# A change to a kernel

A Trainium2 kernel in Tile. Each change is traced through the code before it is run; then its result is given, and at the end why.

## The inputs

From the reference program:

~~~python
kernel_name = 'mk_sandwich_d1_jaxref_r8_cf1b76'
~~~

The reference program's inputs, by name, type and shape:

~~~text
L0_attn_x: float32 [16, 256, 256]
L0_attn_W_Q: float32 [16, 256, 128]
L0_attn_W_K: float32 [16, 256, 128]
L0_attn_W_V: float32 [16, 256, 128]
L0_attn_W_O: float32 [16, 128, 256]
L0_attn_b_Q: float32 [16, 128]
L0_attn_b_K: float32 [16, 128]
L0_attn_b_V: float32 [16, 128]
L0_attn_b_O: float32 [256]
L0_ffn_gate_W_packed: int32 [2048, 128]
L0_ffn_gate_scales: float32 [2048, 8]
L0_ffn_up_W_packed: int32 [2048, 128]
L0_ffn_up_scales: float32 [2048, 8]
L0_ffn_down_W_packed: int32 [256, 1024]
L0_ffn_down_scales: float32 [256, 64]
~~~

## The kernel

This version passes the check below.

~~~python
import math
from collections import deque
from contextlib import ExitStack
import concourse.bass as bass
import concourse.tile as tile
from concourse import mybir
from concourse._compat import with_exitstack
from concourse.masks import make_identity
F32 = mybir.dt.float32
F32R = mybir.dt.float32r
I32 = mybir.dt.int32
AF = mybir.ActivationFunctionType
ALU = mybir.AluOpType
B, S, D, H, E, FF = 16, 256, 256, 16, 128, 2048
P = 128
NT = B * S
TB = 512
NBLK = NT // TB
NG = 8
BIG = 1.0e30
EPS = 1e-5
@with_exitstack
def kernel_body(
    ctx: ExitStack,
    tc: tile.TileContext,
    x: bass.AP,
    wq: bass.AP,
    wk: bass.AP,
    wv: bass.AP,
    wo: bass.AP,
    bq: bass.AP,
    bk: bass.AP,
    bv: bass.AP,
    bo: bass.AP,
    gp: bass.AP,
    gs: bass.AP,
    up: bass.AP,
    us: bass.AP,
    dp: bass.AP,
    ds: bass.AP,
    out: bass.AP,
):
    nc = tc.nc
    qscale = -1.0 / math.sqrt(E)
    const = ctx.enter_context(tc.tile_pool(name="const", bufs=1))
    wp = ctx.enter_context(tc.tile_pool(name="w", bufs=2))
    work = ctx.enter_context(tc.tile_pool(name="work", bufs=2))
    small = ctx.enter_context(tc.tile_pool(name="small", bufs=3))
    dram = ctx.enter_context(tc.tile_pool(name="dram", bufs=1, space=bass.MemoryType.DRAM))
    ps = ctx.enter_context(tc.tile_pool(name="ps", bufs=1, space=bass.MemoryType.PSUM))
    def f(ap):
        return ap.bitcast(F32)
    ident = const.tile([P, P], F32, name="ident")
    make_identity(nc, ident)
    mask = const.tile([P, 2 * P], F32, name="mask")
    nc.gpsimd.memset(mask, 0.0)
    nc.gpsimd.affine_select(
        out=mask[:, P:], in_=mask[:, P:], pattern=[[-1, P]],
        compare_op=ALU.is_ge, fill=BIG, base=0, channel_multiplier=1,
    )
    mhalf = const.tile([P, 4], F32, name="mhalf")
    nc.gpsimd.memset(mhalf, -0.5)
    bqk = const.tile([P, 3, H], F32, name="bqk")
    bqs = const.tile([P, H], F32, name="bqs")
    bob = const.tile([P, D], F32, name="bob")
    x1d = dram.tile([NT, D], F32, name="x1d")
    XT = {}
    ready = set()
    urgent, idle = deque(), deque()
    turn = [0]
    marks = {}
    lag = [0]
    def front(ins):
        marks.setdefault(ins.ins.engine, deque(maxlen=2)).append(ins.ins)
    def step(jobs):
        while jobs:
            with ExitStack() as behind:
                for m in marks.values():
                    behind.enter_context(tc.issue_after(m[lag[0]]))
                try:
                    next(jobs[0])
                    return
                except StopIteration:
                    jobs.popleft()
    def tick(every=2, often=1):
        turn[0] += 1
        for _ in range(often):
            step(urgent)
        if turn[0] % every == 0:
            step(idle)
    def finish(jobs):
        while jobs:
            step(jobs)
    def await_(found, key):
        while key not in found:
            step(urgent if urgent else idle)
    def half(t, b, hf):
        r = b * TB + hf * S
        return t[r : r + S, :].rearrange("(t p) d -> p t d", p=P)
    pow_ins = []
    def ln_stats(srcs):
        n = len(srcs)
        st = small.tile([P, 4, 6], F32, tag="st", name="st")
        mv = small.tile([P, 4, 2], F32, tag="mv", name="mv")
        rs = small.tile([P, 4], F32, tag="rs", name="rs")
        for t in range(n):
            nc.vector.bn_stats(st[:, t, :], srcs[t])
        for t in range(n):
            nc.vector.bn_aggr(mv[:, t, :], st[:, t, :])
        nc.vector.tensor_scalar(rs[:, :n], mv[:, :n, 1], EPS, None, ALU.add)
        pow_ins[:] = [nc.gpsimd.tensor_tensor(rs[:, :n], rs[:, :n], mhalf[:, :n], ALU.pow)]
        return mv, rs
    def pairs_of_h(ap, out):
        return ap.rearrange("p (two h) -> p two h" if out else "p (h two) -> p two h", two=2)
    def ln_apply(dst, src, mv, rs, t):
        return nc.vector.tensor_scalar(dst, src, mv[:, t, 0:1], rs[:, t : t + 1], ALU.subtract, ALU.mult)
    def ln_shift(mv, rs, n):
        nb = small.tile([P, 4], F32, tag="nb", name="nb")
        nc.vector.scalar_tensor_tensor(nb[:, :n], mv[:, :n, 0], -1.0, rs[:, :n], ALU.mult, ALU.mult)
        return nb
    def ln_apply_act(dst, src, nb, rs, t):
        nc.scalar.activation(dst, src, AF.Identity, bias=nb[:, t : t + 1], scale=rs[:, t : t + 1])
    def x_load(src, b, hf):
        xs = work.tile([P, 2, D], F32, tag="xs", name="xs", bufs=4)
        nc.sync.dma_start(xs, half(src, b, hf))
        return xs
    def wide(name):
        return work.tile([P, 4, D], F32, tag="wide", name=name, bufs=4)
    def spread(hop, tr):
        to = hop.rearrange("(k j) a n -> a j k n", k=4)
        for a in range(4):
            nc.sync.dma_start(to[a], tr[32 * a : 32 * (a + 1)])
    def turn_tokens(hop, xn):
        tr = wide("xtr").rearrange("p a b -> p (a b)").rearrange("p (k m i) -> p k m i", k=4, m=8)
        for kt in range(2):
            nc.vector.transpose(
                tr[:, :, 4 * kt : 4 * kt + 4, :].rearrange("p k t i -> p t k i"),
                xn[:, :, kt * P : (kt + 1) * P].rearrange("p t (k j) -> p t k j", k=4),
            )
            yield
        spread(hop, tr.rearrange("p k m i -> p k (m i)"))
        yield
    def split_tokens(key, hop):
        xr = wide("xr")
        nc.sync.dma_start(xr, hop)
        xr = xr.rearrange("p a (m i) -> p m a i", m=8)
        for _ in range(5):
            yield
        xt = work.tile([P, 2, 2, TB], F32R, tag="xT", name="xT", bufs=4)
        for kt in range(2):
            src = xr[:, 4 * kt : 4 * kt + 4]
            hi, lo = (xt[:, h, kt, :].rearrange("p (t a i) -> p t a i", t=4, a=4) for h in range(2))
            nc.scalar.copy(hi, src)
            yield
            nc.gpsimd.tensor_tensor(lo, src, f(hi), ALU.subtract)
            yield
        XT[key] = xt
        ready.add(key)
    def ln1(b):
        xs = [x_load(x, b, hf) for hf in range(2)]
        yield
        yield
        mv, rs = ln_stats([xs[hf][:, t, :] for hf in range(2) for t in range(2)])
        yield
        yield
        yield
        xn = wide("xn")
        for t in range(4):
            ln_apply(xn[:, t, :], xs[t // 2][:, t % 2, :], mv, rs, t)
            yield
        hop = dram.tile([P, 4, 2 * P], F32, tag="xhop", name="xhop", bufs=2)
        yield from turn_tokens(hop, xn)
        yield from split_tokens((1, b), hop)
    def to_xT(b, hf, xn, tag):
        tp = ps.tile([P, 2, S], F32, tag=tag, name="tpx")
        for kt in range(2):
            for t in range(2):
                nc.tensor.transpose(
                    tp[:, kt, t * P : (t + 1) * P], xn[:, t, kt * P : (kt + 1) * P], ident
                )
        if hf == 0:
            XT[1, b] = work.tile([P, 2, 2, TB], F32R, tag="xT", name="xT", bufs=4)
        cols = slice(hf * S, (hf + 1) * S)
        hi, lo = XT[1, b][:, 0, :, cols], XT[1, b][:, 1, :, cols]
        nc.scalar.copy(hi, tp)
        return nc.vector.tensor_tensor(lo, tp, f(hi), ALU.subtract)
    def ln1_now(b):
        xs = [x_load(x, b, hf) for hf in range(2)]
        yield
        mvrs = [ln_stats([xs[hf][:, t, :] for t in range(2)]) for hf in range(2)]
        front(pow_ins[0])
        xn = wide("xn")
        for hf in range(2):
            for t in range(2):
                front(ln_apply(xn[:, 2 * hf + t, :], xs[hf][:, t, :], *mvrs[hf], t))
        w_split(0, "k")
        for hf in range(2):
            front(to_xT(b, hf, xn[:, 2 * hf : 2 * hf + 2, :], ("pk", "pq")[hf]))
        ready.add((1, b))
    W = {}
    RAW = {}
    WD = {}
    def w_raw(g, n):
        src = {"q": wq, "k": wk, "v": wv, "o": wo}[n]
        raw = work.tile([P, 512], F32, tag="raw", name=f"raw{n}", bufs=5)
        nc.sync.dma_start(raw, src[g])
        RAW[g, n] = raw
    def w_tile(n):
        return wp.tile([P, 2, 512], F32R, tag=f"w{n}", name=f"w{n}", bufs=2)
    def w_split(p, n):
        raw = RAW.pop((p, n))
        w = w_tile(n)
        c = qscale if n == "q" else 1.0
        nc.scalar.activation(w[:, 0], raw, AF.Copy, scale=c)
        if n in "vo":
            nc.gpsimd.tensor_tensor(w[:, 1], raw, f(w[:, 0]), ALU.subtract)
        else:
            nc.vector.scalar_tensor_tensor(w[:, 1], raw, c, f(w[:, 0]), ALU.mult, ALU.subtract)
        WD[p, n] = dram.tile([P, 2, 512], F32, name=f"w{n}{p}")
        nc.sync.dma_start(WD[p, n], f(w))
        if p + 1 < NG:
            w_raw(p + 1, n)
        W[p, n] = w.rearrange("p s (k c) -> p s k c", k=2)
    def split(p, n):
        w_split(p, n)
        yield
    def w_get(p, n):
        if p < NG:
            urgent.append(split(p, n))
        elif p < len(pairs):
            w = w_tile(n)
            nc.sync.dma_start(f(w), WD[p % NG, n])
            W[p, n] = w.rearrange("p s (k c) -> p s k c", k=2)
    MOVING_LAST = ((0, 0), (1, 0), (0, 1))
    STATIONARY_LAST = ((0, 0), (0, 1), (1, 0))
    def mm3(o, terms, passes=STATIONARY_LAST, start=True, stop=True, shared=False):
        todo = [(lhs(a), rhs(c)) for lhs, rhs in terms for a, c in passes]
        for i, (lhs, rhs) in enumerate(todo):
            nc.tensor.matmul(
                o, lhs, rhs, start=start and i == 0, stop=stop and i == len(todo) - 1, skip_group_check=shared
            )
    units = [(b, g, j) for b in range(NBLK) for g in range(NG) for j in range(2)]
    N = len(units)
    pairs = [(b, g) for b in range(NBLK) for g in range(NG)]
    Q, K, V, PR, PT, PH, Z, PO = {}, {}, {}, {}, {}, {}, {}, {}
    def st_qk(i):
        b, g, j = units[i]
        h = 2 * g + j
        await_(ready, (1, b))
        await_(W, (i // 2, "k"))
        await_(W, (i // 2, "q"))
        xt = XT[1, b]
        wk_, wq_ = W[i // 2, "k"], W[i // 2, "q"]
        cols = slice(j * E, (j + 1) * E)
        pk = ps.tile([P, TB], F32, tag="pk", name="pk")
        mm3(pk, [(lambda a, kt=kt: wk_[:, a, kt, cols], lambda c, kt=kt: xt[:, c, kt, :]) for kt in range(2)], MOVING_LAST)
        kh = work.tile([P, TB], F32R, tag="kh", name="kh")
        kl = work.tile([P, TB], F32R, tag="kl", name="kl")
        kr = work.tile([P, 2, P], F32, tag="kr", name="kr")
        bias = bqk[:, 1, h : h + 1]
        nc.scalar.activation(kh, pk, AF.Identity, bias=bias)
        nc.scalar.activation(kr, pk.rearrange("p (a c) -> p a c", a=2)[:, :, 0:P], AF.Identity, bias=bias)
        nc.vector.scalar_tensor_tensor(kl, pk, bias, f(kh), ALU.add, ALU.subtract)
        K[i] = (kh, kl, kr)
        pq = ps.tile([P, TB], F32, tag="pq", name="pq")
        mm3(pq, [(lambda a, kt=kt: wq_[:, a, kt, cols], lambda c, kt=kt: xt[:, c, kt, :]) for kt in range(2)], MOVING_LAST)
        qh = work.tile([P, 2, P], F32R, tag="qh", name="qh")
        ql = work.tile([P, 2, P], F32R, tag="ql", name="ql")
        qr = work.tile([P, 2, P], F32, tag="qr", name="qr")
        bias = bqs[:, h : h + 1]
        pq2 = pq.rearrange("p (a c) -> p a c", a=2)
        nc.scalar.activation(qh, pq2[:, :, P:], AF.Identity, bias=bias)
        front(nc.scalar.activation(qr, pq2[:, :, 0:P], AF.Identity, bias=bias))
        front(nc.vector.scalar_tensor_tensor(ql, pq2[:, :, P:], bias, f(qh), ALU.add, ALU.subtract))
        Q[i] = (qh, ql, qr)
    def st_v(p, hf):
        await_(W, (p, "v"))
        xt, w = XT[1, pairs[p][0]], W[p, "v"]
        pv = ps.tile([P, 2, 2 * E], F32, tag="pv", name="pv")
        for bi in range(2):
            tok = slice(bi * S + hf * P, bi * S + hf * P + P)
            mm3(pv[:, bi, :], [(lambda a, kt=kt: xt[:, a, kt, tok], lambda c, kt=kt: w[:, c, kt, :]) for kt in range(2)])
        if hf == 0:
            vh = work.tile([P, 2, 2 * E], F32R, tag="vh", name="vh")
            vl = work.tile([P, 2, 2 * E], F32R, tag="vl", name="vl")
            front(nc.scalar.copy(vh, pv))
            front(nc.vector.tensor_tensor(vl, pv, f(vh), ALU.subtract))
            V[p] = [vh, vl, None]
        else:
            vr = work.tile([P, 2, 2 * E], F32, tag="vr", name="vr")
            front(nc.scalar.copy(vr, pv))
            V[p][2] = vr
    def st_s(u):
        qh, ql, qr = Q.pop(u)
        kh, kl, kr = K.pop(u)
        pr = work.tile([P, 3, 2, P], F32, tag="pr", name="pr")
        mn = small.tile([P, 2, 2], F32, tag="mn", name="mn")
        sm = small.tile([P, 2, 2], F32, tag="sm", name="sm")
        rc = small.tile([P, 2, 2], F32, tag="rc", name="rc")
        for bi in range(2):
            sc = ps.tile([P, 3 * P], F32, tag="sc", name="sc", bufs=2)
            ks = slice(bi * S, (bi + 1) * S)
            nc.tensor.matmul(sc[:, 0:P], qr[:, bi, :], kr[:, bi, :], start=True, stop=True)
            mm3(sc[:, P:], [(lambda a: (qh, ql)[a][:, bi, :], lambda c: (kh, kl)[c][:, ks])])
            for q, cs in ((0, slice(0, P)), (1, slice(P, 3 * P))):
                nc.vector.tensor_tensor_reduce(
                    sc[:, cs], sc[:, cs], mask[:, 2 * P - (cs.stop - cs.start) :], scale=1.0, scalar=3.0e38,
                    op0=ALU.add, op1=ALU.min, accum_out=mn[:, bi, q : q + 1],
                )
            scb = sc.rearrange("p (a c) -> p a c", a=3)
            parts = ((0, slice(0, 1)), (1, slice(1, 3)))
            for q, cs in parts:
                front(
                    nc.scalar.activation(
                        pr[:, cs, bi, :], scb[:, cs, :], AF.Exp, bias=mn[:, bi, q : q + 1], scale=-1.0,
                        accum_out=sm[:, bi, q : q + 1],
                    )
                )
            front(nc.vector.reciprocal(rc[:, bi, :], sm[:, bi, :]))
            for q, cs in parts:
                nc.gpsimd.tensor_scalar(
                    pr[:, cs, bi, :], pr[:, cs, bi, :], rc[:, bi, q : q + 1], 1.0, ALU.mult, ALU.mult
                )
        PR[u] = pr
    def st_t(u):
        pr = PR.pop(u)
        tr = work.tile([P, 4, 6, 32], F32, tag="tr", name="tr")
        front(
            nc.vector.transpose(
                tr.rearrange("p k m i -> p m k i"), pr.rearrange("p c b (k j) -> p (c b) k j", k=4)
            )
        )
        hop = dram.tile([P, 4, 6 * 32], F32, tag="hop", name="hop", bufs=3)
        spread(hop, tr.rearrange("p k m i -> p k (m i)"))
        pt = work.tile([P, 4, 6, 32], F32, tag="pt", name="pt")
        nc.sync.dma_start(pt.rearrange("p a m i -> p a (m i)"), hop)
        PT[u] = pt
    def st_p(u):
        pt = PT.pop(u).rearrange("p a m i -> p m a i")
        ph = work.tile([P, 2, 2, P], F32R, tag="ph", name="ph")
        pl = work.tile([P, 2, 2, P], F32R, tag="pl", name="pl")
        pd = work.tile([P, 2, P], F32, tag="pd", name="pd")
        four = [t.rearrange("p c b (a i) -> p (c b) a i", a=4) for t in (ph, pl)]
        front(nc.scalar.copy(four[0], pt[:, 0:4]))
        nc.gpsimd.tensor_tensor(four[1], pt[:, 0:4], f(four[0]), ALU.subtract)
        front(nc.scalar.copy(pd.rearrange("p b (a i) -> p b a i", a=4), pt[:, 4:6]))
        PH[u] = (ph, pl, pd)
    def st_z(u):
        b, g, j = units[u]
        ph, pl, pd = PH.pop(u)
        vh, vl, vr = V[u // 2]
        e = slice(j * E, (j + 1) * E)
        pz = ps.tile([P, TB], F32, tag="pz", name="pz")
        for bi in range(2):
            o = pz[:, bi * S : (bi + 1) * S]
            mm3(o, [(lambda a: (vh, vl)[a][:, bi, e], lambda c: (ph, pl)[c][:, :, bi, :])], MOVING_LAST, stop=False)
            nc.tensor.matmul(o[:, P:], vr[:, bi, e], pd[:, bi, :], start=False, stop=True)
        zh = work.tile([P, TB], F32R, tag="zh", name="zh", bufs=3)
        zl = work.tile([P, TB], F32R, tag="zl", name="zl", bufs=3)
        bias = bqk[:, 2, 2 * g + j : 2 * g + j + 1]
        front(nc.scalar.activation(zh, pz, AF.Identity, bias=bias))
        front(nc.vector.scalar_tensor_tensor(zl, pz, bias, f(zh), ALU.add, ALU.subtract))
        Z[u] = (zh, zl)
    def st_o(p, half):
        b, g = pairs[p]
        await_(W, (p, "o"))
        w = W[p, "o"]
        z = [Z[2 * p + j] for j in range(2)]
        if g == 0:
            PO[b, half] = ps.tile([P, 2, D], F32, tag=f"po{half}", name="po")
        po = PO[b, half]
        for t in range(2):
            tok = slice((2 * half + t) * P, (2 * half + t + 1) * P)
            mm3(
                po[:, t, :], [(lambda a, j=j: z[j][a][:, tok], lambda c, j=j: w[:, c, j, :]) for j in range(2)],
                start=g == 0 and t == 0, stop=g == NG - 1, shared=True,
            )
        if g == NG - 1:
            if half == 0:
                PO[b] = wide("att")
            a = PO[b][:, 2 * half : 2 * half + 2, :]
            front(nc.vector.tensor_tensor(a, po, bob.unsqueeze(1).to_broadcast([P, 2, D]), ALU.add))
            if half == 1:
                urgent.append(mid(b, PO.pop(b)))
    HOP2 = {}
    def mid(b, att):
        a = [att[:, t, :] for t in range(4)]
        xs = [x_load(x, b, hf) for hf in range(2)]
        xt = [xs[t // 2][:, t % 2, :] for t in range(4)]
        mv, rs = ln_stats(a)
        yield
        yield
        for t in range(4):
            ln_apply(a[t], a[t], mv, rs, t)
            yield
            if t % 2:
                hf = t // 2
                nc.gpsimd.tensor_tensor(xs[hf], xs[hf], att[:, 2 * hf : 2 * hf + 2, :], ALU.add)
                nc.sync.dma_start(half(x1d, b, hf), xs[hf])
                yield
        mv, rs = ln_stats(xt)
        yield
        yield
        xn = wide("xn")
        for t in range(4):
            ln_apply(pairs_of_h(xn[:, t, :], True), pairs_of_h(xt[t], False), mv, rs, t)
            yield
        HOP2[b] = dram.tile([P, 4, 2 * P], F32, name=f"xhop{b}")
        yield from turn_tokens(HOP2[b], xn)
        ready.add((0, b))
    FW = {}
    FD = {}
    FSRC = {"g": (gp, gs), "u": (up, us), "d": (dp, ds)}
    def f_tile(n):
        return wp.tile([P, 2, 2, 256], F32R, tag=f"f{n}", name=f"w{n}", bufs=2)
    def f_make(g, n):
        psrc, ssrc = FSRC[n]
        def temp(dtype, name):
            return work.tile([P, 2, 256], dtype, tag="raw", name=name, bufs=5)
        ld = temp(F32, "ld")
        pk, sc = ld[:, 0, :].bitcast(I32), ld[:, 1, :]
        nc.sync.dma_start(pk, psrc[g])
        nc.sync.dma_start(sc, ssrc[g].unsqueeze(1).to_broadcast([8, 16, 256]))
        yield
        yield
        c, sg, t, v = temp(I32, "codes"), temp(F32, "sg"), temp(F32, "t"), temp(F32, "v")
        nc.vector.tensor_scalar(c[:, 0, :], pk, 15, None, ALU.bitwise_and)
        nc.vector.tensor_scalar(c[:, 1, :], pk, 4, 15, ALU.arith_shift_right, ALU.bitwise_and)
        nc.vector.tensor_scalar(sg, c, 8.0, -2.0, ALU.is_ge, ALU.mult)
        yield
        nc.vector.tensor_scalar(c, c, 7, None, ALU.bitwise_and)
        nc.vector.tensor_scalar(t, c, 4.0, 0.5, ALU.max, ALU.mult)
        yield
        nc.vector.scalar_tensor_tensor(v, c, 0.5, t, ALU.mult, ALU.add)
        nc.vector.tensor_scalar(t, c, 6.0, 8.0, ALU.max, ALU.subtract)
        nc.gpsimd.tensor_tensor(v, v, t, ALU.add)
        yield
        yield
        nc.vector.scalar_tensor_tensor(v, sg, 1.0, v, ALU.add, ALU.mult)
        nc.gpsimd.tensor_tensor(v, v, sc.unsqueeze(1).to_broadcast([P, 2, 256]), ALU.mult)
        yield
        yield
        w = f_tile(n)
        nc.scalar.copy(w[:, 0], v)
        nc.gpsimd.tensor_tensor(w[:, 1], v, f(w[:, 0]), ALU.subtract)
        FD[g, n] = dram.tile([P, 2, 2, 256], F32, name=f"f{n}{g}")
        nc.sync.dma_start(FD[g, n], f(w))
        FW[0, g, n] = w
        yield
    def f_get(sb, g, n):
        if sb == 0:
            idle.append(f_make(g, n))
        elif sb < NBLK // 2:
            w = f_tile(n)
            nc.sync.dma_start(f(w), FD[g, n])
            FW[sb, g, n] = w
    I = {}
    def st_gu(q, c):
        sb, g, bb = parts[q]
        b = 2 * sb + bb
        await_(ready, (2, b))
        for n in "gu":
            await_(FW, (sb, g, n))
        xt = XT[2, b]
        wg, wu = FW[sb, g, "g"], FW[sb, g, "u"]
        cols = slice(c * P, (c + 1) * P)
        pg = ps.tile([P, TB], F32, tag=("pk", "pq")[c], name="pg")
        mm3(pg, [(lambda a, kt=kt: wg[:, a, kt, cols], lambda s, kt=kt: xt[:, s, kt, :]) for kt in range(2)], MOVING_LAST)
        pu = ps.tile([P, TB], F32, tag="sc", name="pu", bufs=2)
        mm3(pu, [(lambda a, kt=kt: wu[:, a, kt, cols], lambda s, kt=kt: xt[:, s, kt, :]) for kt in range(2)], MOVING_LAST)
        ge = work.tile([P, TB], F32, tag="kh", name="ge")
        nc.scalar.activation(ge, pg, AF.Gelu_apprx_tanh)
        it = work.tile([P, TB], F32, tag="kl", name="it")
        nc.vector.tensor_tensor(it, pu, ge, ALU.mult)
        th, tl, bufs = (("zh", "zl", 3), ("ph", "pl", 2))[c]
        ih = work.tile([P, TB], F32R, tag=th, name="ih", bufs=bufs)
        il = work.tile([P, TB], F32R, tag=tl, name="il", bufs=bufs)
        front(nc.scalar.copy(ih, it))
        front(nc.vector.tensor_tensor(il, it, f(ih), ALU.subtract))
        I[q, c] = (ih, il)
    ACC = {}
    X1 = {}
    def st_d(q, halves, cs=(0, 1)):
        sb, g, bb = parts[q]
        b = 2 * sb + bb
        await_(FW, (sb, g, "d"))
        w = FW[sb, g, "d"]
        i = [I[q, c] for c in range(2)]
        for c in cs if len(cs) == 1 else ((0, 1),):
            c = (c,) if isinstance(c, int) else c
            for half in halves:
                if g == 0 and 0 in c:
                    ACC[b, half] = ps.tile([P, 2, D], F32, tag=(("po0", "po1"), ("pv", "pz"))[bb][half], name="pd")
                po = ACC[b, half]
                for t in range(2):
                    n = 2 * half + t
                    tok = slice(n * P, (n + 1) * P)
                    mm3(
                        po[:, t, :], [(lambda a, k=k: i[k][a][:, tok], lambda s, k=k: w[:, s, k, :]) for k in c],
                        start=g == 0 and t == 0 and 0 in c, stop=g == NG - 1 and 1 in c, shared=True,
                    )
                if g == NG - 1 and 1 in c:
                    a = work.tile([P, 2, D], F32, tag="fa", name="fa")
                    front(nc.vector.tensor_copy(a, po))
                    urgent.append(end(b, half, a))
    def end(b, half, a):
        r = b * TB + half * S
        xs = X1[b][half]
        mv, rs = ln_stats([a[:, t, :] for t in range(2)])
        yield
        yield
        nb = ln_shift(mv, rs, 2)
        for t in range(2):
            ln_apply_act(a[:, t, :], a[:, t, :], nb, rs, t)
        (nc.vector if b == NBLK - 1 else nc.gpsimd).tensor_tensor(xs, xs, a, ALU.add)
        nc.sync.dma_start(out[r : r + S, :].rearrange("(t p) d -> p t d", p=P), xs)
        yield
    def scale_bias():
        nc.gpsimd.tensor_scalar(bqs, bqk[:, 0, :], qscale, 1.0, ALU.mult, ALU.mult)
        yield
    first = ln1_now(0)
    next(first)
    for n in "kqvo":
        w_raw(0, n)
    nc.sync.dma_start(bqk[:, 0, :], bq)
    nc.sync.dma_start(bqk[:, 1, :], bk)
    nc.sync.dma_start(bqk[:, 2, :], bv)
    nc.sync.dma_start(bob, bo.unsqueeze(0).to_broadcast([P, D]))
    warm = ps.tile([P, 4, P], F32, tag="pz", name="warm")
    for n in range(24):
        nc.tensor.transpose(warm[:, n % 4, :], ident, ident)
    urgent.append(first)
    finish(urgent)
    urgent.append(scale_bias())
    for n in "qv":
        urgent.append(split(0, n))
    finish(urgent)
    for n in "kq":
        w_get(1, n)
    w_get(0, "o")
    w_get(1, "v")
    for i in range(-3, N + 1):
        p = i // 2
        odd = i % 2 == 1
        if p >= 0:
            if not odd and p < len(pairs):
                b, g = pairs[p]
                if g == 1 and b + 1 < NBLK:
                    urgent.append(ln1(b + 1))
                if b == NBLK - 1 and 1 <= g < 4:
                    f_get(0, 0, "gud"[g - 1])
                if b == NBLK - 1 and 4 <= g < 6:
                    urgent.append(split_tokens((2, g - 4), HOP2[g - 4]))
                for n in "kqv":
                    w_get(p + 2, n)
            if odd:
                w_get(p + 1, "o")
        if 0 <= i + 2 < N:
            st_s(i + 2)
            tick()
        fills = [None, None]
        if not odd and p - 1 >= 0:
            fills = [lambda hf=hf: st_o(p - 1, hf) for hf in range(2)]
        if odd and 0 <= p + 1 < len(pairs):
            fills = [lambda hf=hf: st_v(p + 1, hf) for hf in range(2)]
        if fills[0]:
            fills[0]()
            tick()
        if 0 <= i < N:
            st_z(i)
            tick()
        if i + 3 < N:
            st_qk(i + 3)
            tick()
            tick()
        if fills[1]:
            fills[1]()
            tick()
        if 0 <= i + 2 < N:
            st_t(i + 2)
        if 0 <= i + 1 < N:
            st_p(i + 1)
            tick()
    parts = [(sb, g, bb) for sb in range(NBLK // 2) for g in range(NG) for bb in range(2)]
    lag[0] = -1
    for q in range(len(parts) + 1):
        stages = []
        if q < len(parts):
            sb, g, bb = parts[q]
            if bb == 0:
                if g + 1 < NG:
                    for n in "gud":
                        f_get(sb, g + 1, n)
                else:
                    for n in "gud":
                        f_get(sb + 1, 0, n)
            if g == 3 and sb + 1 < NBLK // 2:
                b = 2 * sb + 2 + bb
                await_(ready, (0, b))
                urgent.append(split_tokens((2, b), HOP2[b]))
            if g == NG - 2:
                b = 2 * sb + bb
                X1[b] = [x_load(x1d, b, hf) for hf in range(2)]
            stages.extend((st_gu, (q, c)) for c in range(2))
        if 0 < q < len(parts):
            stages.extend((st_d, (q - 1, (hf,))) for hf in range(2))
            stages = [stages[n] for n in (0, 2, 1, 3)]
        elif q > 0:
            stages.extend((st_d, (q - 1, (0, 1), (c,))) for c in range(2))
        for st, args in stages:
            st(*args)
            tick(1, 2 if q < 2 or q >= len(parts) - 2 else 1)
    finish(urgent)
_OUTS = [((NT, D), "float32")]
def kernel(**inputs):
    import numpy as np
    import concourse.bacc as bacc
    from concourse.bass_utils import run_bass_kernel_spmd
    a = {n.removeprefix("L0_"): np.asarray(v) for n, v in inputs.items()}
    def heads(w):
        return w.reshape(NG, 2, 2, P, E).transpose(0, 3, 2, 1, 4).reshape(NG, P, 512)
    def rows(w):
        return w.reshape(NG, P, 2, P).transpose(0, 3, 2, 1).reshape(NG, P, 256)
    def row_scales(s):
        return s.reshape(NG, P, 2, 8).transpose(0, 3, 2, 1).reshape(NG, 8, 256)
    laid = {
        "x": a["attn_x"].reshape(NT, D),
        "wq": heads(a["attn_W_Q"]),
        "wk": heads(a["attn_W_K"]),
        "wv": heads(a["attn_W_V"]),
        "wo": a["attn_W_O"].reshape(NG, 2, E, D).transpose(0, 2, 1, 3).reshape(NG, P, 512),
        "bq": a["attn_b_Q"].T,
        "bk": a["attn_b_K"].T,
        "bv": a["attn_b_V"].T,
        "bo": a["attn_b_O"],
        "gp": rows(a["ffn_gate_W_packed"]),
        "gs": row_scales(a["ffn_gate_scales"]),
        "up": rows(a["ffn_up_W_packed"]),
        "us": row_scales(a["ffn_up_scales"]),
        "dp": a["ffn_down_W_packed"].reshape(D, NG, P).transpose(1, 2, 0),
        "ds": a["ffn_down_scales"].reshape(D, NG, 8).transpose(1, 2, 0),
    }
    nc = bacc.Bacc("TRN2", target_bir_lowering=False, num_devices=1, dynamic_dma_scratch_size=1024)
    arrays, args = {}, []
    for name, v in laid.items():
        v = np.ascontiguousarray(v)
        arrays[f"in_{name}"] = v
        args.append(nc.dram_tensor(f"in_{name}", v.shape, mybir.dt.from_np(v.dtype), kind="ExternalInput").ap())
    for i, (shape, dtype) in enumerate(_OUTS):
        dt = mybir.dt.from_np(np.dtype(dtype))
        args.append(nc.dram_tensor(f"out_{i}", shape, dt, kind="ExternalOutput").ap())
    with tile.TileContext(nc) as tc:
        kernel_body(tc, *args)
    r = run_bass_kernel_spmd(nc, [arrays], core_ids=[0])
    return r.results[0]["out_0"].reshape(B, S, D)
~~~

## The check

Each version is built for the chip and then run in the instruction-level simulator with its race detector on. The run must end, and the outputs must be finite and agree with the reference within bounds. A version can fail by a data race, a semaphore race, a deadlock, NaN or inf, wrong values, a read of memory that it has not written, or a refusal by the build. The simulator fills memory that was never written with NaN and refuses most reads of bytes that still belong to an earlier tile. Tile gives a tile its slot at its first write; tiles of one tag take their slots in the order in which the code first writes them, while other ready work may be reordered; a deadlock over slots is found when the kernel is built. The race detector takes semaphore waits and drains, with what follows from them, as order. Queue order serves between TensorE's matmuls and transposes, except in the row-tile case below; on another engine it does not order a compute instruction's write after an earlier compute instruction's read, whatever the distance. It also counts as data races, when nothing orders them, two engines on one PSUM bank and 32-partition quadrant, reads included; two matmuls from different row tiles of one tiling mode into one bank and quadrant; and two Pool instructions in which different Q7 cores both read or both write the same 16 partitions, the cores being counted from each operand's start partition. A wait on an engine's compute instruction covers its earlier compute instructions. Most reads of SBUF or PSUM bytes last written under another tensor's name are refused, padding included.

## Change 1, to the kernel above

~~~diff
--- before.py
+++ after.py
@@ -66,6 +66,13 @@
     x1d = dram.tile([NT, D], F32, name="x1d")
     XT = {}
     ready = set()
+    queue = [None]
+    def dma(dst, src):
+        if queue[0] is None:
+            queue[0] = nc.sync.dma_start(dst, src).ins
+            return
+        with tc.issue_after(queue[0]):
+            queue[0] = nc.sync.dma_start(dst, src).ins
     urgent, idle = deque(), deque()
     turn = [0]
     marks = {}
@@ -82,8 +89,12 @@
                     return
                 except StopIteration:
                     jobs.popleft()
+    late = deque()
     def tick(every=2, often=1):
         turn[0] += 1
+        while late and late[0][0] <= turn[0]:
+            _, do, args = late.popleft()
+            do(*args)
         for _ in range(often):
             step(urgent)
         if turn[0] % every == 0:
@@ -122,14 +133,14 @@
         nc.scalar.activation(dst, src, AF.Identity, bias=nb[:, t : t + 1], scale=rs[:, t : t + 1])
     def x_load(src, b, hf):
         xs = work.tile([P, 2, D], F32, tag="xs", name="xs", bufs=4)
-        nc.sync.dma_start(xs, half(src, b, hf))
+        dma(xs, half(src, b, hf))
         return xs
     def wide(name):
         return work.tile([P, 4, D], F32, tag="wide", name=name, bufs=4)
     def spread(hop, tr):
         to = hop.rearrange("(k j) a n -> a j k n", k=4)
         for a in range(4):
-            nc.sync.dma_start(to[a], tr[32 * a : 32 * (a + 1)])
+            dma(to[a], tr[32 * a : 32 * (a + 1)])
     def turn_tokens(hop, xn):
         tr = wide("xtr").rearrange("p a b -> p (a b)").rearrange("p (k m i) -> p k m i", k=4, m=8)
         for kt in range(2):
@@ -138,13 +149,16 @@
                 xn[:, :, kt * P : (kt + 1) * P].rearrange("p t (k j) -> p t k j", k=4),
             )
             yield
+        for _ in range(6):
+            yield
         spread(hop, tr.rearrange("p k m i -> p k (m i)"))
-        yield
+        for _ in range(2):
+            yield
     def split_tokens(key, hop):
         xr = wide("xr")
-        nc.sync.dma_start(xr, hop)
+        dma(xr, hop)
         xr = xr.rearrange("p a (m i) -> p m a i", m=8)
-        for _ in range(5):
+        for _ in range(7):
             yield
         xt = work.tile([P, 2, 2, TB], F32R, tag="xT", name="xT", bufs=4)
         for kt in range(2):
@@ -203,7 +217,7 @@
     def w_raw(g, n):
         src = {"q": wq, "k": wk, "v": wv, "o": wo}[n]
         raw = work.tile([P, 512], F32, tag="raw", name=f"raw{n}", bufs=5)
-        nc.sync.dma_start(raw, src[g])
+        dma(raw, src[g])
         RAW[g, n] = raw
     def w_tile(n):
         return wp.tile([P, 2, 512], F32R, tag=f"w{n}", name=f"w{n}", bufs=2)
@@ -216,11 +230,13 @@
             nc.gpsimd.tensor_tensor(w[:, 1], raw, f(w[:, 0]), ALU.subtract)
         else:
             nc.vector.scalar_tensor_tensor(w[:, 1], raw, c, f(w[:, 0]), ALU.mult, ALU.subtract)
-        WD[p, n] = dram.tile([P, 2, 512], F32, name=f"w{n}{p}")
-        nc.sync.dma_start(WD[p, n], f(w))
+        W[p, n] = w.rearrange("p s (k c) -> p s k c", k=2)
         if p + 1 < NG:
             w_raw(p + 1, n)
-        W[p, n] = w.rearrange("p s (k c) -> p s k c", k=2)
+        late.append((turn[0] + 6, w_keep, (p, n, w)))
+    def w_keep(p, n, w):
+        WD[p, n] = dram.tile([P, 2, 512], F32, name=f"w{n}{p}")
+        dma(WD[p, n], f(w))
     def split(p, n):
         w_split(p, n)
         yield
@@ -229,7 +245,7 @@
             urgent.append(split(p, n))
         elif p < len(pairs):
             w = w_tile(n)
-            nc.sync.dma_start(f(w), WD[p % NG, n])
+            dma(f(w), WD[p % NG, n])
             W[p, n] = w.rearrange("p s (k c) -> p s k c", k=2)
     MOVING_LAST = ((0, 0), (1, 0), (0, 1))
     STATIONARY_LAST = ((0, 0), (0, 1), (1, 0))
@@ -333,7 +349,7 @@
         hop = dram.tile([P, 4, 6 * 32], F32, tag="hop", name="hop", bufs=3)
         spread(hop, tr.rearrange("p k m i -> p k (m i)"))
         pt = work.tile([P, 4, 6, 32], F32, tag="pt", name="pt")
-        nc.sync.dma_start(pt.rearrange("p a m i -> p a (m i)"), hop)
+        dma(pt.rearrange("p a m i -> p a (m i)"), hop)
         PT[u] = pt
     def st_p(u):
         pt = PT.pop(u).rearrange("p a m i -> p m a i")
@@ -396,7 +412,6 @@
             if t % 2:
                 hf = t // 2
                 nc.gpsimd.tensor_tensor(xs[hf], xs[hf], att[:, 2 * hf : 2 * hf + 2, :], ALU.add)
-                nc.sync.dma_start(half(x1d, b, hf), xs[hf])
                 yield
         mv, rs = ln_stats(xt)
         yield
@@ -405,6 +420,8 @@
         for t in range(4):
             ln_apply(pairs_of_h(xn[:, t, :], True), pairs_of_h(xt[t], False), mv, rs, t)
             yield
+        for hf in range(2):
+            dma(half(x1d, b, hf), xs[hf])
         HOP2[b] = dram.tile([P, 4, 2 * P], F32, name=f"xhop{b}")
         yield from turn_tokens(HOP2[b], xn)
         ready.add((0, b))
@@ -419,8 +436,8 @@
             return work.tile([P, 2, 256], dtype, tag="raw", name=name, bufs=5)
         ld = temp(F32, "ld")
         pk, sc = ld[:, 0, :].bitcast(I32), ld[:, 1, :]
-        nc.sync.dma_start(pk, psrc[g])
-        nc.sync.dma_start(sc, ssrc[g].unsqueeze(1).to_broadcast([8, 16, 256]))
+        dma(pk, psrc[g])
+        dma(sc, ssrc[g].unsqueeze(1).to_broadcast([8, 16, 256]))
         yield
         yield
         c, sg, t, v = temp(I32, "codes"), temp(F32, "sg"), temp(F32, "t"), temp(F32, "v")
@@ -443,16 +460,15 @@
         w = f_tile(n)
         nc.scalar.copy(w[:, 0], v)
         nc.gpsimd.tensor_tensor(w[:, 1], v, f(w[:, 0]), ALU.subtract)
+        for _ in range(3):
+            yield
         FD[g, n] = dram.tile([P, 2, 2, 256], F32, name=f"f{n}{g}")
-        nc.sync.dma_start(FD[g, n], f(w))
-        FW[0, g, n] = w
+        dma(FD[g, n], f(w))
         yield
     def f_get(sb, g, n):
-        if sb == 0:
-            idle.append(f_make(g, n))
-        elif sb < NBLK // 2:
+        if sb < NBLK // 2:
             w = f_tile(n)
-            nc.sync.dma_start(f(w), FD[g, n])
+            dma(f(w), FD[g, n])
             FW[sb, g, n] = w
     I = {}
     def st_gu(q, c):
@@ -513,7 +529,9 @@
         for t in range(2):
             ln_apply_act(a[:, t, :], a[:, t, :], nb, rs, t)
         (nc.vector if b == NBLK - 1 else nc.gpsimd).tensor_tensor(xs, xs, a, ALU.add)
-        nc.sync.dma_start(out[r : r + S, :].rearrange("(t p) d -> p t d", p=P), xs)
+        for _ in range(1 if b == NBLK - 1 else 4):
+            yield
+        dma(out[r : r + S, :].rearrange("(t p) d -> p t d", p=P), xs)
         yield
     def scale_bias():
         nc.gpsimd.tensor_scalar(bqs, bqk[:, 0, :], qscale, 1.0, ALU.mult, ALU.mult)
@@ -522,10 +540,10 @@
     next(first)
     for n in "kqvo":
         w_raw(0, n)
-    nc.sync.dma_start(bqk[:, 0, :], bq)
-    nc.sync.dma_start(bqk[:, 1, :], bk)
-    nc.sync.dma_start(bqk[:, 2, :], bv)
-    nc.sync.dma_start(bob, bo.unsqueeze(0).to_broadcast([P, D]))
+    dma(bqk[:, 0, :], bq)
+    dma(bqk[:, 1, :], bk)
+    dma(bqk[:, 2, :], bv)
+    dma(bob, bo.unsqueeze(0).to_broadcast([P, D]))
     warm = ps.tile([P, 4, P], F32, tag="pz", name="warm")
     for n in range(24):
         nc.tensor.transpose(warm[:, n % 4, :], ident, ident)
@@ -535,10 +553,6 @@
     for n in "qv":
         urgent.append(split(0, n))
     finish(urgent)
-    for n in "kq":
-        w_get(1, n)
-    w_get(0, "o")
-    w_get(1, "v")
     for i in range(-3, N + 1):
         p = i // 2
         odd = i % 2 == 1
@@ -547,14 +561,10 @@
                 b, g = pairs[p]
                 if g == 1 and b + 1 < NBLK:
                     urgent.append(ln1(b + 1))
-                if b == NBLK - 1 and 1 <= g < 4:
-                    f_get(0, 0, "gud"[g - 1])
+                if b == 1 and g == 0:
+                    idle.extend(f_make(fg, n) for fg in range(NG) for n in "gud")
                 if b == NBLK - 1 and 4 <= g < 6:
                     urgent.append(split_tokens((2, g - 4), HOP2[g - 4]))
-                for n in "kqv":
-                    w_get(p + 2, n)
-            if odd:
-                w_get(p + 1, "o")
         if 0 <= i + 2 < N:
             st_s(i + 2)
             tick()
@@ -578,22 +588,20 @@
             tick()
         if 0 <= i + 2 < N:
             st_t(i + 2)
+        for pn, n in ((p + 3, "k"), (p + 3, "q")) if odd else ((p + 2, "v"), (p + 1, "o")):
+            w_get(pn, n)
         if 0 <= i + 1 < N:
             st_p(i + 1)
             tick()
     parts = [(sb, g, bb) for sb in range(NBLK // 2) for g in range(NG) for bb in range(2)]
+    finish(idle)
+    for n in "gud":
+        f_get(0, 0, n)
     lag[0] = -1
     for q in range(len(parts) + 1):
         stages = []
         if q < len(parts):
             sb, g, bb = parts[q]
-            if bb == 0:
-                if g + 1 < NG:
-                    for n in "gud":
-                        f_get(sb, g + 1, n)
-                else:
-                    for n in "gud":
-                        f_get(sb + 1, 0, n)
             if g == 3 and sb + 1 < NBLK // 2:
                 b = 2 * sb + 2 + bb
                 await_(ready, (0, b))
@@ -610,6 +618,9 @@
         for st, args in stages:
             st(*args)
             tick(1, 2 if q < 2 or q >= len(parts) - 2 else 1)
+        if q < len(parts) and bb == 0:
+            for n in "gud":
+                f_get(*((sb, g + 1) if g + 1 < NG else (sb + 1, 0)), n)
     finish(urgent)
 _OUTS = [((NT, D), "float32")]
 def kernel(**inputs):
~~~

### Trace

1. The diff, in order.
- `queue`/`dma`: every sync-queue DMA gets an issue edge from the previous one.
- `late` deque: `tick` runs entries whose turn has come.
- `x_load`, `spread`, `turn_tokens`, `split_tokens`: chained DMAs, 6, 2 and 7 yields (tags xs, wide, xT).
- `w_split`: the store to `WD` moves to `w_keep`, 6 turns later (tags wk, wq, wv, wo).
- `w_get`, `st_t`: chained.
- `mid`: the x1d stores move after the last `ln_apply`.
- `f_make`: store 3 yields later, no `FW[0,g,n]`; `f_get` always loads from `FD`.
- `end`: 4 yields (1 for the last b) between the residual add and the store (tags fa, xs).
- Preloads before the loop removed; `w_get` calls moved after `st_t`; `f_make` jobs go to idle at b=1, g=0; `finish(idle)`; `f_get` moved after the stages of each q.

2. Does the DMA chain make a cycle by itself? All its edges point backwards in program order, as do those of `step`. So a cycle needs a tile first written before, in program order, the last accessor of the tile that holds its slot. Each tag has to be tested for that.

3. Tag wk, bufs 2. `w_get(p + 3, "k")` runs at odd i, so pair n is asked for at i = 2n-5. Pair n-2 is last read by `st_qk(2n-3)` at i = 2n-6. Earlier, so good. wv: pair n at i = 2n-4, last `st_v(n-2)` at i = 2n-5. wo: pair n at i = 2n-2, `st_o(n-2)` in the same iteration but before the moved `w_get`. All three hold.

4. Are the keeps before the reuse? Splits of pair 0 happen at turn 0, so their keeps for k, q, v run at turn 6, in the `tick` after `st_s(1)` at i=-1. The k2 split, the first to reuse k0's slot, is queued at the end of i=-1 and runs at turn 11. A middle trip: `ln1(1)` is queued at i=2 and takes about 30 steps; `await_` for (3,"v") at i=5 drains it without advancing `turn`. v3 is then split in i=5, v5 is asked for at the end of i=6, more than 6 turns later. Each w tile is kept before its slot is reused. `WD[0,"k"]` is first loaded at i=11, long after its keep.

5. Tag raw, bufs 5. Weight raws end with p=7, whose last split (o) is queued at i=12 and drained before i=16, where `f_make` jobs begin. Each job takes 5 tiles, and idle runs one job at a time. The generator passes `fg` and `n` when each item is made, so no stale names. `finish(idle)` guarantees every `FD[g, n]` before `f_get(0, 0, n)`. `FW` entries then all come from `f_get`; f tiles of g+1 are written after the stages of (g, bb=0), which include the last `st_d` of g-1. Two slots suffice.

6. `mid`: `x1d` is stored from `xs` after `ln_apply` only read it; the bytes are the same sums. The jobs of urgent run one by one, so xs (4 slots) is not exceeded there. Loads of `X1` start at q=12; `mid(7)` takes about 26 steps, and 12 + 40 steps are available by then.

7. Tag fa has no `bufs` argument, so 2 slots from the work pool. It is first written by `front(nc.vector.tensor_copy(a, po))` and last read by the add in `end`. Four such tiles come close together: b=0 at q=15 (from part 14), b=1 at q=16. Does the longer `end` still release them in time?

8. Steps of `end(0, 0)` now: 1 stats, 2 nothing, 3 shift, apply, add, then first of four yields, 4, 5, 6 nothing, 7 the store and a yield, 8 stops and passes on to the next job. Before the change, the fourth step already started the next job.

9. Urgent before q=15: `mid(7)` and two `split_tokens` of 11 steps, about 48 steps, against 4 + 8 + 13*4 = 64 available. It is empty; a backlog would only delay `end` more. Stages at q=15 are gu0, d0, gu1, d1, each followed by one urgent step. d0 writes fa#1 and queues `end(0,0)`; step 1. gu1; step 2. d1 writes fa#2 and queues `end(0,1)`; step 3, which emits the last read of fa#1.

10. q=16: gu0; step 4. d0 writes fa#3 in fa#1's slot, released. Step 5. gu1; step 6. d1 writes fa#4, which needs fa#2's slot. `end(0,1)` has not started: none of its `bn_stats`, `ln_apply_act` or add is emitted. In the old schedule its third step had just emitted the add here, so the old count fitted exactly.

11. Could the scheduler still run `end(0,1)` first, since it is only later in the code? `front` has recorded the copy into fa#4 as the newest Vector mark. `lag[0] = -1` makes `step` use `m[-1]`, the newest mark. `end(0,1)` starts two steps later, and its Vector `bn_stats` on fa#2 gets an `issue_after` edge from the fa#4 copy or from a later Vector mark, which itself could be placed earlier. The next step tests which mark it is.

12. After d1 at q=16 the tick is step 7 (store). q=17 gu0: its Vector mark is `il`'s subtract of `st_gu(17,0)`; then step 8 starts `end(0,1)`, bound to that subtract. Is that subtract held behind the fa#4 copy? The `il` of c=0 is a zl tile (3 slots). Older c=0 tiles are freed by `st_d` matmuls that do not need fa#4, so this mark alone does not close the ring by data. PSUM: part 17 gu0 uses pk and sc, also free.

13. Other links from fa#4: step 7, run just after the copy, emits only a DMA on sync, and the marks hold no sync engine, so no edge. In step 8 the marks are newest only: Vector `il` of gu(17,0). `bn_stats` of fa#2 therefore depends on that subtract. The subtract is preceded in code by the fa#4 copy on the same engine. If tiles wait for slots while other Vector work passes, the subtract can go first and the ring stays open. If the scheduler keeps an engine's queue behind its blocked head, it closes.

14. A further ring by data: fa#4's copy frees po of (b=1, half 1), tag pz. Who needs it? ACC for (bb=1, half 1), g=0 of sb=1 (part 17) is written by `st_d(17)` at q=18. By then `end(0,1)` has had step 8 at q=17 gu0, then its step 2 after d0, and its step 3, with the add, after gu1. The add needs no mark beyond gu(17,1)'s `il`, and gu(17,1) needs pq and sc, ph and pl slots of part 16, freed by `st_d(15)`'s matmuls. None needs fa#4. The shift in that step takes small-tag nb, st, mv, rs with 3 slots each; free.

15. So only the treatment of a blocked first write decides. Work may be reordered when ready, and the later subtract and `bn_stats` are ready without fa#4. By that rule fa#4 is placed after `end(0,1)`. The sync chain: the `X1` and f loads at q=16..18 close no fa ring. Later `end(1,*)` run after. At the end, b=6 and b=7: `end(6,0)` takes 4 yields; with `often` 2 at q=62, 63, 64 the steps are more frequent. q=63: d0 queues `end(6,0)`, 2 steps; gu1, 2 steps (3, 4); d1, 2 steps (5, 6). q=64: stages are c=0 then c=1; after c=0 steps 7 and then 8, which starts `end(6,1)` with the marks before the fa copies. Then c=1 copies half 0 into fa#3 (fa#1 free) and half 1 into fa#4, needing fa#2, whose `end(6,1)` has emitted only its stats.

16. At q=64 both copies are Vector marks within c=1, and fa#4's copy is the newest. The next step of `end(6,1)` emits nothing; the one after emits `ln_shift`, a Vector `scalar_tensor_tensor`, with an edge from `m[-1]`, the fa#4 copy. `ln_apply_act` on fa#2 reads that nb, and the add reads fa#2 after it. fa#4 copy waits for fa#2's release; the release waits for the add; that waits for `ln_shift`; that waits for the fa#4 copy. The ring is closed with no reordering able to open it.

17. The fault with certainty is the fa ring at q=64, found when the build assigns slots; q=16 has the same inversion but may be reordered away. The forecast is a deadlock.

Verdict before the run: it deadlocks (chance of passing: 10 in 100).

### Result

The version deadlocked.

~~~text
DeadlockException: Deadlock detected!
Tile fa_21029 (needed by I-21030, InstTensorCopy from kernel.py::520) is waiting for a slot of tag 'fa' (without tag= or offset=, a tile's tag is its name) of pool 'work' (bufs=2); all of that tag's slots are held by fa_20991, fa_21021.
If the tiles on a line above must be live at the same time, raise bufs= for their tag or give some of them another tag.
  line 663, in kernel: with tile.TileContext(nc) as tc:
~~~

## Trying a fix

Step 16 found this ring. `fa_21029`, written by `I-21030`, is the last block's half 1. Six matmuls separate it from `fa_21021`, half 0, as at q=64. `fa_20991` is `end(6,1)`'s tile, whose release follows `I-21030`. Four slots remove the wait and keep the delayed stores.

~~~diff
--- before.py
+++ after.py
@@ -517,5 +517,5 @@
                     )
                 if g == NG - 1 and 1 in c:
-                    a = work.tile([P, 2, D], F32, tag="fa", name="fa")
+                    a = work.tile([P, 2, D], F32, tag="fa", name="fa", bufs=4)
                     front(nc.vector.tensor_copy(a, po))
                     urgent.append(end(b, half, a))
~~~

Each group of four close `fa` tiles gets its own slots, at q=16 and at q=64; the next group comes 16 parts later, after the old adds. The cost is 4 KiB more per partition, about 201 KiB by a count of the large tiles, which should fit. The four `xs` slots still cover the `X1` loads. A race hidden by the failed build is the main remaining risk. Chance of passing: 86 in 100.

The patched version passed the check.

The run confirms that `bufs=4` cures the fault for the check, with no race behind it; the patched version was not run on a chip. The patch adds no order and keeps every delayed store. It gives up 4 KiB per partition; the total of about 201 KiB is only shown to fit. `w_keep` still relies on a turn count before slot reuse and reload, which held here.

## Why change 1 failed

The rule that decides is in the code: `issue_after(m[lag[0]])` with `lag[0] = -1` ties a job's next Vector instruction behind the newest Vector mark, even when that mark is a copy still waiting for a slot. Two slots then suffice only if `end(6, 1)` emits its add before that copy is written. The old `end` did so: `end(6, 1)` made its third step after the c=0 stage of q=64.

On a chip. The build stops while the instructions are being ordered, so no program exists and nothing reaches a chip.

The trace in hindsight. The forecast was right, and by the real cause. Steps 15 and 16 decided it: `end(6,1)` starting only at step 8, and the newest mark being the copy that waits.

Step 14 is false in "ph and pl slots of part 16, freed by `st_d(15)`'s matmuls": with 2 slots, part 17 takes those of part 15. It is also false that the shift takes st, mv and rs: `ln_shift` takes only nb, and the other three are taken by `ln_stats` in the first step of `end`. Step 15 is false in "the `X1` and f loads at q=16..18": X1 loads come at q=12 and 13, then 28 and 29.

Steps 13 and 15 rested on an assumption about how blocked first writes are passed over. The result supports it: the named tiles are those of q=64, so the inversion at q=16 did not stop the build. The patched version, with four slots, waits for neither.

To carry over. When yields are added to a job in a shared queue, recount at the last trips how many steps pass before the next job's last read of its tile, against the tag's slots. Check also whether an order edge ties that job behind the very write that waits for the slot.
